# A change to a kernel

A Trainium2 kernel in raw Bass. Each change is traced through the code before it is run; then its result is given, and at the end why.

## The inputs

From the reference program:

~~~python
kernel_name = 'mk_conv_preact_d1_conv_nchw128_r4_928f8c'
_drawn_inputs = setup_inputs
def setup_inputs(seed: int=0):
    np.random.seed(seed)
    _w = jnp.asarray
    def _rec_inputs():
        import jax
        import jax.numpy as jnp
        _gk = jax.random.key(seed)
        x = -7.109e-05 + 0.9999 * jax.random.normal(jax.random.fold_in(_gk, 1), (8, 32, 64, 64), jnp.float32)
        return x
    x = _rec_inputs()
    def _L0_conv_setup():
        import jax, jax.numpy as jnp
        import numpy as np
        B, C, H, W = (8, 32, 64, 64)
        KERNELS = [1, 3, 5]
        def _dwconv(x, w, k):
            return jax.lax.conv_general_dilated(x, w, window_strides=(1, 1), padding=[(k // 2, k // 2), (k // 2, k // 2)], dimension_numbers=('NCHW', 'OIHW', 'NCHW'), feature_group_count=x.shape[1])
        key = jax.random.key(seed)
        ks = jax.random.split(key, 5)
        x = jax.random.normal(ks[0], (B, C, H, W), jnp.float32)
        w1 = jax.random.normal(ks[1], (4 * C, 1, 1, 1), jnp.float32) * 0.2
        w3 = jax.random.normal(ks[2], (4 * C, 1, 3, 3), jnp.float32) * 0.1
        w5 = jax.random.normal(ks[3], (4 * C, 1, 5, 5), jnp.float32) * 0.05
        w_proj = jax.random.normal(ks[4], (4 * C, 12 * C, 1, 1), jnp.float32) * 0.02
        return {'x': x, 'w1': w1, 'w3': w3, 'w5': w5, 'w_proj': w_proj}
    _L0_conv_all = _L0_conv_setup()
    _L0_conv_in = {k: v for k, v in _L0_conv_all.items() if k in ('w1', 'w3', 'w5', 'w_proj')}
    del _L0_conv_all
    return {'x': x, 'L0_conv_w1': _L0_conv_in['w1'], 'L0_conv_w3': _L0_conv_in['w3'], 'L0_conv_w5': _L0_conv_in['w5'], 'L0_conv_w_proj': _L0_conv_in['w_proj']}
def setup_inputs(seed=0):
    import zlib
    import numpy as np
    out = dict(_drawn_inputs(seed))
    spreads = {}
    factors = {}
    for name, (base, spread) in spreads.items():
        noise = np.random.default_rng([zlib.crc32(name.encode()), seed]).standard_normal(out[name].shape)
        drawn = base * np.exp(spread * noise) if base else spread * noise
        out[name] = jnp.asarray(drawn.astype(out[name].dtype))
    for name, factor in factors.items():
        out[name] = (out[name] * factor).astype(out[name].dtype)
    return out
~~~

## The kernel

This version passes the check below.

~~~python
from contextlib import ExitStack
import concourse.bass as bass
from concourse import mybir
ALU = mybir.AluOpType
ACT = mybir.ActivationFunctionType
F32 = mybir.dt.float32
F32R = mybir.dt.float32r
B, C, H, W = 8, 32, 64, 64
PH, PW = H // 2, W // 2
P = 4 * C
HALF = P // 2
PAIRS = B // 2
EPS = 1e-5
BANK_ROWS = 512 // PW
BANKS = PH // BANK_ROWS
PITCH = PW + 2
G_ROWS = PH + 4
G_SIZE = G_ROWS * PITCH + 4
S_SIZE = PH * PITCH + 4
INNER = [(0, 0)] + [(dy, dx) for dy in (-1, 0, 1) for dx in (-1, 0, 1) if (dy, dx) != (0, 0)]
PE_RING = []
POOL_TAPS = [(0, 2), (-2, -2), (-2, 2), (2, -2), (2, 2)]
RING = [(dy, dx) for dy in range(-2, 3) for dx in range(-2, 3) if max(abs(dy), abs(dx)) == 2]
DVE_FIRST, DVE_LAST = (0, -2), (0, -2)
_rest = [t for t in RING if t not in PE_RING + POOL_TAPS + [DVE_FIRST]]
DVE_TAPS = [DVE_FIRST] + _rest
PE_TAPS = INNER + PE_RING
N_INNER, N_PE, N_DVE = len(INNER), len(PE_TAPS), len(DVE_TAPS)
N_PROD = len(POOL_TAPS) - 1
PROD_SIZE = max((PH - abs(dy)) * (PW - abs(dx)) for dy, dx in POOL_TAPS[1:])
N_PADS = 7
N_STEP = N_DVE - 1
def w5_col(tap):
    return (tap[0] + 2) * 5 + tap[1] + 2
W3_AT, W1_AT = 25, 34
N_COEF = 35
def w3_col(tap):
    return W3_AT + (tap[0] + 1) * 3 + tap[1] + 1
def span(d, lo, hi):
    return max(lo, -d), min(hi, PH - d)
def build(nc, x, w1, w3, w5, wp, out):
    with ExitStack() as ctx:
        def sb(name, shape, dt):
            return ctx.enter_context(nc.sbuf_tensor(name, shape, dt))
        def ps(name, shape):
            return ctx.enter_context(nc.psum_tensor(name, shape, F32))
        def sem(name):
            return ctx.enter_context(nc.semaphore(name))
        X = sb("X", [P, PAIRS, PH, W], F32)
        Y = sb("Y", [P, PH, PW, 2], F32)
        G = sb("G", [P, B, G_SIZE], F32)
        HI = sb("HI", [P, 2, S_SIZE], F32R)
        LO = sb("LO", [P, 2, S_SIZE], F32R)
        PSUMED = sb("POOLSUM", [P, 2, PH, PW], F32)
        PROD = sb("PROD", [P, 2, N_PROD, PROD_SIZE], F32)
        F = sb("F", [P, 2, PH * PW], F32)
        wp_sb = sb("wp_sb", [P, 3 * P], F32)
        w_sb = sb("w_sb", [P, N_COEF], F32)
        coef = sb("coef", [P, N_COEF], F32)
        wpT = sb("wpT", [P, 3, P], F32)
        weff = sb("weff", [P, N_PE, P], F32)
        whi = sb("whi", [P, N_PE, P], F32R)
        wlo = sb("wlo", [P, N_PE, P], F32R)
        ident = sb("ident", [P, P], F32)
        ident_ph = sb("ident_ph", [P, P], F32)
        wp_ph = sb("wp_ph", [P, 3, P], F32)
        avg = sb("avg", [P, P], F32)
        mhalf = sb("mhalf", [P, PAIRS], F32)
        st = sb("st", [P, PAIRS, 4, 6], F32)
        agg = sb("agg", [P, PAIRS, 2], F32)
        dev = sb("dev", [P, PAIRS], F32)
        dev2 = sb("dev2", [P, PAIRS], F32)
        vare = sb("vare", [P, PAIRS], F32)
        rstd = sb("rstd", [P, PAIRS], F32)
        nbias = sb("nbias", [P, PAIRS], F32)
        YP = ps("YP", [P, 2, PH * PW])
        ACC = ps("ACC", [P, PH, PW])
        WT_PS = ps("WT_PS", [P, 512])
        SMALL = ps("SMALL", [P, 512])
        COEF_PS = SMALL[:, 0:N_COEF]
        COMB = SMALL[:, 40:40 + 2 * PAIRS].rearrange("p (t s) -> p t s", s=2)
        x_loaded = [sem(f"x_loaded{t}") for t in range(PAIRS)]
        x_top = sem("x_top")
        wp_loaded, w_loaded = sem("wp_loaded"), sem("w_loaded")
        const_step, pads_zero = sem("const_step"), sem("pads_zero")
        permuted = sem("permuted")
        wt_ready, coef_ready = sem("wt_ready"), sem("coef_ready")
        wpT_ready, coef_copied = sem("wpT_ready"), sem("coef_copied")
        w5_scaled, weff_step = sem("w5_scaled"), sem("weff_step")
        whi_ready, wlo_ready = sem("whi_ready"), sem("wlo_ready")
        bn_done, agg_done, comb_done = sem("bn_done"), sem("agg_done"), sem("comb_done")
        stat_step, rstd_done, stats_ready = sem("stat_step"), sem("rstd_done"), sem("stats_ready")
        stat_step_in = sem("stat_step_in")
        g_ready, hi_ready, lo_ready = sem("g_ready"), sem("hi_ready"), sem("lo_ready")
        first_prod, prod_ready, prod_added = sem("first_prod"), sem("prod_ready"), sem("prod_added")
        acc_step, acc0_done, f_ready = sem("acc_step"), sem("acc0_done"), sem("f_ready")
        inner_done, conv_done, y_copied = sem("inner_done"), sem("conv_done"), sem("y_copied")
        row_added, last_added, stored = sem("row_added"), sem("last_added"), sem("stored")
        def image(tile, b, at, rows):
            size = rows * PITCH
            return tile[:, bass.ds(b, 1), at:at + size].rearrange("p b (r c) -> p (b r) c", c=PITCH)
        def g_image(b):
            return image(G, b, 2 * PITCH, PH)[:, :, 2:PITCH]
        def g_tap(b, tap, full=False):
            dy, dx = tap
            v = image(G, b, (2 + dy) * PITCH + 2 + dx, PH)[:, :, 0:PW]
            (r0, r1), (c0, c1) = ((0, PH), (0, PW)) if full else (span(dy, 0, PH), span(dx, 0, PW))
            return v[:, r0:r1, c0:c1]
        def part(tile, tap):
            (r0, r1), (c0, c1) = span(tap[0], 0, PH), span(tap[1], 0, PW)
            return tile[:, r0:r1, c0:c1]
        def prod(par, k):
            (r0, r1), (c0, c1) = span(POOL_TAPS[k + 1][0], 0, PH), span(POOL_TAPS[k + 1][1], 0, PW)
            return PROD[:, par, k, 0:(r1 - r0) * (c1 - c0)].rearrange("p (r c) -> p r c", c=c1 - c0)
        def s_image(tile, b):
            return image(tile, b, 0, PH)[:, :, 2:PITCH]
        def of5(tap):
            return coef[:, w5_col(tap):w5_col(tap) + 1]
        block = ctx.enter_context(nc.Block())
        def load_x(eng, t, s, r0, r1):
            for par in range(2):
                for i in range(2):
                    p0 = HALF * par + C * i
                    src = x[2 * t + par].rearrange("c (h i) w -> i c h w", i=2)[i]
                    eng.dma_start(X[p0:p0 + C, t, r0:r1, :], src[:, r0:r1, :]).then_inc(s, 16)
        @block.sync
        def _(sp):
            load_x(sp, 0, x_top, 0, PH // 2)
            load_x(sp, 0, x_loaded[0], PH // 2, PH)
            for t in range(1, PAIRS):
                load_x(sp, t, x_loaded[t], 0, PH)
            def store(t, par, half):
                r0 = half * BANK_ROWS
                for i in range(2):
                    p0 = HALF * par + C * i
                    dst = out[bass.ds(2 * t + par, 1)].rearrange("b c (h i) w -> i (b c) h w", i=2)[i]
                    src = X[p0:p0 + C, bass.ds(t, 1), r0:r0 + BANK_ROWS, :].rearrange("p t h w -> p (t h) w")
                    sp.dma_start(dst[:, r0:r0 + BANK_ROWS, :], src).then_inc(stored, 16)
            with sp.Fori(0, PAIRS - 1) as t:
                for half in range(2):
                    sp.wait_ge(row_added, 2 * t + half + 2)
                    for par in range(2):
                        store(t, par, half)
            for half in range(2):
                sp.wait_ge(row_added, B - 2 + half + 2)
                store(PAIRS - 1, 0, half)
            for half in range(2):
                sp.wait_ge(last_added, 2 * half + 2)
                store(PAIRS - 1, 1, half)
            sp.wait_ge(stored, 16 * 2 * 2 * B)
        @block.gpsimd
        def _(pool):
            pool.memset(ident[:, :], 0.0).then_inc(const_step, 1)
            pool.memset(avg[:, :], 0.0).then_inc(const_step, 1)
            pool.wait_ge(const_step, 2)
            pool.affine_select(out=ident[:, :], in_=ident[:, :], compare_op=ALU.not_equal, fill=1.0,
                               base=0, pattern=[[-1, P]], channel_multiplier=1).then_inc(const_step, 1)
            pool.affine_select(out=avg[:, :], in_=avg[:, :], compare_op=ALU.not_equal, fill=0.5,
                               base=0, pattern=[[-1, P]], channel_multiplier=1).then_inc(const_step, 1)
            a = avg[:, :].rearrange("p (b i c) -> p b i c", b=2, i=2)
            for i in range(2):
                pool.wait_ge(const_step, 4 + i)
                pool.affine_select(out=a[:, :, i, :], in_=a[:, :, i, :], compare_op=ALU.not_equal, fill=0.5,
                                   base=-C * (1 - i), pattern=[[-HALF, 2], [-1, C]],
                                   channel_multiplier=1).then_inc(const_step, 1)
            pool.memset(mhalf[:, :], -0.5).then_inc(const_step, 1)
            for tile in (HI, LO):
                v = tile[:, :, 0:PH * PITCH].rearrange("p b (r c) -> p b r c", c=PITCH)
                pool.memset(v[:, :, :, 0:2].bitcast(F32), 0.0).then_inc(pads_zero, 1)
                pool.memset(tile[:, :, PH * PITCH:S_SIZE].bitcast(F32), 0.0).then_inc(pads_zero, 1)
            v = G[:, :, 0:G_ROWS * PITCH].rearrange("p b (r c) -> p b r c", c=PITCH)
            pool.memset(v[:, :, 2:PH + 2, 0:2], 0.0).then_inc(pads_zero, 1)
            pool.memset(G[:, :, 0:2 * PITCH], 0.0).then_inc(pads_zero, 1)
            pool.memset(G[:, :, (PH + 2) * PITCH:G_SIZE], 0.0).then_inc(pads_zero, 1)
            def zeros_there():
                pool.wait_ge(pads_zero, N_PADS)
            def inv_std(n, a, b):
                pool.wait_ge(const_step, 7)
                pool.wait_ge(stat_step, n)
                pool.tensor_tensor(rstd[:, a:b], vare[:, a:b], mhalf[:, a:b], ALU.pow).then_inc(rstd_done, 1)
            def prepare(b, par, first=False):
                pool.wait_ge(hi_ready, b + 1)
                if not first:
                    pool.wait_ge(inner_done, b - 1)
                zeros_there()
                pool.tensor_tensor(s_image(LO, par), g_image(b), s_image(HI, par).bitcast(F32),
                                   ALU.subtract).then_inc(lo_ready, 1)
                pool.wait_ge(first_prod, b + 1)
                for k in range(N_PROD):
                    pool.wait_ge(prod_ready, N_PROD * b + k + 1)
                    if k > 0:
                        pool.wait_ge(prod_added, N_PROD * b + k)
                    dst = part(PSUMED[:, par, :, :], POOL_TAPS[k + 1])
                    pool.tensor_tensor(dst, dst, prod(par, k), ALU.add).then_inc(prod_added, 1)
            def residual(t, p1, half, need):
                r0 = half * BANK_ROWS
                pool.wait_ge(y_copied, need)
                zeros_there()
                xr = X[0:p1, bass.ds(t, 1), r0:r0 + BANK_ROWS, :].rearrange("p t h w -> p (t h w)")
                yr = Y[0:p1, r0:r0 + BANK_ROWS, :, :].rearrange("p h w j -> p (h w j)")
                pool.tensor_tensor(xr, xr, yr, ALU.add).then_inc(row_added, 1)
            pool.sem_inc(row_added, 1)
            inv_std(1, 0, 1)
            pool.wait_ge(whi_ready, 1)
            pool.tensor_tensor(wlo[:, :, :], weff[:, :, :], whi[:, :, :].bitcast(F32),
                               ALU.subtract).then_inc(wlo_ready, 1)
            prepare(0, 0, True)
            inv_std(2, 1, PAIRS)
            prepare(1, 1, True)
            prepare(2, 0)
            with pool.Fori(0, PAIRS - 2) as t:
                prepare(2 * t + 3, 1)
                for half in range(2):
                    residual(t, P, half, 4 * t + 4)
                prepare(2 * t + 4, 0)
            prepare(B - 1, 1)
            for half in range(2):
                residual(PAIRS - 2, P, half, 2 * (B - 2))
            for half in range(2):
                residual(PAIRS - 1, HALF, half, 2 * (B - 1))
        @block.scalar
        def _(act):
            act.dma_start(wp_sb[:, :], wp.rearrange("o c a b -> o (c a b)")).then_inc(wp_loaded, 16)
            act.dma_start(w_sb[:, 0:W3_AT], w5.rearrange("c a h w -> c (a h w)")).then_inc(w_loaded, 16)
            act.dma_start(w_sb[:, W3_AT:W1_AT], w3.rearrange("c a h w -> c (a h w)")).then_inc(w_loaded, 16)
            act.dma_start(w_sb[:, W1_AT:N_COEF], w1.rearrange("c a h w -> c (a h w)")).then_inc(w_loaded, 16)
            act.wait_ge(wt_ready, 1)
            for k in range(3):
                act.activation(wpT[:, k, :].rearrange("p (j i o) -> p j i o", j=2, i=2),
                               WT_PS[:, k * P:(k + 1) * P].rearrange("p (i j o) -> p j i o", j=2, i=2),
                               ACT.Copy).then_inc(wpT_ready, 1)
            act.wait_ge(wpT_ready, 3)
            act.wait_ge(coef_copied, 1)
            for n, tap in enumerate(PE_TAPS):
                act.activation(weff[:, n, :], wpT[:, 2, :], ACT.Copy, scale=of5(tap)).then_inc(w5_scaled, 1)
            def zeros_there():
                act.wait_ge(pads_zero, N_PADS)
            def normalise(b, par, t):
                p0 = HALF * par
                zeros_there()
                rows = X[p0:p0 + HALF, bass.ds(t, 1), :, :].rearrange("p t h (w j) -> p (t h) w j", j=2)
                for j in range(2):
                    act.activation(g_image(b)[HALF * j:HALF * (j + 1)], rows[:, :, :, j], ACT.Identity,
                                   bias=nbias[p0:p0 + HALF, bass.ds(t, 1)],
                                   scale=rstd[p0:p0 + HALF, bass.ds(t, 1)]).then_inc(g_ready, 1)
            def split(b, par, reused=True):
                if reused:
                    act.wait_ge(inner_done, b - 1)
                    act.wait_ge(prod_added, N_PROD * (b - 1))
                    act.wait_ge(f_ready, 1)
                    act.wait_ge(acc_step, N_STEP * (b - 2) + 1)
                act.wait_ge(g_ready, 2 * b + 2)
                zeros_there()
                first = (PSUMED[:, par, :, :], g_tap(b, POOL_TAPS[0], True))
                if reused:
                    act.activation(*first, ACT.Copy, scale=of5(POOL_TAPS[0])).then_inc(first_prod, 1)
                act.activation(s_image(HI, par), g_image(b), ACT.Copy).then_inc(hi_ready, 1)
                if not reused:
                    act.activation(*first, ACT.Copy, scale=of5(POOL_TAPS[0])).then_inc(first_prod, 1)
                for k in range(N_PROD):
                    act.activation(prod(par, k), g_tap(b, POOL_TAPS[k + 1]), ACT.Copy,
                                   scale=of5(POOL_TAPS[k + 1])).then_inc(prod_ready, 1)
            def copy_y(b, par, free=None):
                act.wait_ge(conv_done, b + 1)
                if free is not None:
                    act.wait_ge(row_added, free)
                for j in range(2):
                    act.activation(Y[HALF * par:HALF * (par + 1), :, :, j],
                                   YP[HALF * j:HALF * (j + 1), par, :].rearrange("p (h w) -> p h w", w=PW),
                                   ACT.Copy).then_inc(y_copied, 1)
            act.wait_ge(stats_ready, 1)
            normalise(0, 0, 0)
            split(0, 0, reused=False)
            normalise(1, 1, 0)
            split(1, 1, reused=False)
            act.wait_ge(stats_ready, 2)
            with act.Fori(0, PAIRS - 1) as t:
                normalise(2 * t + 2, 0, t + 1)
                split(2 * t + 2, 0)
                copy_y(2 * t, 0, 2 * t + 1)
                normalise(2 * t + 3, 1, t + 1)
                split(2 * t + 3, 1)
                copy_y(2 * t + 1, 1)
            copy_y(B - 2, 0, B - 1)
        @block.vector
        def _(dve):
            def permute(dst, src):
                dve.tensor_copy(dst.rearrange("p (j i c) -> p j i c", j=2, i=2),
                                src.rearrange("p (i j c) -> p j i c", i=2, j=2)).then_inc(permuted, 1)
            dve.wait_ge(const_step, 4)
            permute(ident_ph[:, :], ident[:, :])
            dve.wait_ge(wp_loaded, 16)
            for k in range(3):
                permute(wp_ph[:, k, :], wp_sb[:, k * P:(k + 1) * P])
            dve.wait_ge(coef_ready, 1)
            dve.tensor_copy(coef[:, :], COEF_PS).then_inc(coef_copied, 1)
            def bn(t):
                for q in range(4):
                    if t == 0 and q == 0:
                        dve.wait_ge(x_top, 64)
                    elif t == 0 and q == 2 or q == 0:
                        dve.wait_ge(x_loaded[t], 64)
                    rows = X[:, t, q * PH // 4:(q + 1) * PH // 4, :].rearrange("p h w -> p (h w)")
                    dve.bn_stats(st[:, t, q, :], rows).then_inc(bn_done, 1)
            def aggregate(t):
                dve.wait_ge(bn_done, 4 * t + 4)
                dve.bn_aggr(agg[:, t, :], st[:, t, :, :].rearrange("p q s -> p (q s)")).then_inc(agg_done, 1)
            def variance(n, a, b):
                dve.wait_ge(comb_done, n)
                dve.tensor_tensor(dev[:, a:b], agg[:, a:b, 0], COMB[:, a:b, 0], ALU.subtract).then_inc(stat_step_in, 1)
                dve.wait_ge(stat_step_in, 2 * n - 1)
                dve.tensor_tensor(dev2[:, a:b], dev[:, a:b], dev[:, a:b], ALU.mult).then_inc(stat_step_in, 1)
                dve.wait_ge(stat_step_in, 2 * n)
                dve.scalar_tensor_tensor(vare[:, a:b], dev2[:, a:b], EPS, COMB[:, a:b, 1],
                                         ALU.add, ALU.add).then_inc(stat_step, 1)
            def bias(n, a, b):
                dve.wait_ge(rstd_done, n)
                dve.scalar_tensor_tensor(nbias[:, a:b], COMB[:, a:b, 0], -1.0, rstd[:, a:b],
                                         ALU.mult, ALU.mult).then_inc(stats_ready, 1)
            def add_w3(*taps):
                for n in taps:
                    dve.wait_ge(w5_scaled, n + 1)
                    dve.scalar_tensor_tensor(weff[:, n, :], wpT[:, 1, :], coef[:, w3_col(INNER[n]):w3_col(INNER[n]) + 1],
                                             weff[:, n, :], ALU.mult, ALU.add).then_inc(weff_step, 1)
            dve.wait_ge(wpT_ready, 3)
            dve.wait_ge(coef_copied, 1)
            add_w3(0, 1, 2)
            bn(0)
            aggregate(0)
            add_w3(3, 4)
            variance(1, 0, 1)
            add_w3(5, 6)
            bias(1, 0, 1)
            add_w3(7, 8)
            dve.scalar_tensor_tensor(weff[:, 0, :], wpT[:, 0, :], coef[:, W1_AT:W1_AT + 1],
                                     weff[:, 0, :], ALU.mult, ALU.add).then_inc(weff_step, 1)
            dve.wait_ge(weff_step, N_INNER + 1)
            dve.wait_ge(w5_scaled, N_PE)
            dve.tensor_copy(whi[:, :, :], weff[:, :, :]).then_inc(whi_ready, 1)
            def chain_step(b, par, k, first=False):
                tap = DVE_TAPS[k]
                if k == 0:
                    dve.wait_ge(g_ready, 2 * b + 2)
                    if first:
                        dve.tensor_scalar(ACC[:, :, :], g_tap(b, tap, True), of5(tap), None,
                                          ALU.mult).then_inc(acc_step, 1)
                        return
                    dve.wait_ge(f_ready, b)
                    dve.wait_ge(prod_added, N_PROD * (b + 1))
                    dve.scalar_tensor_tensor(ACC[:, :, :], g_tap(b, tap, True), of5(tap), PSUMED[:, par, :, :],
                                             ALU.mult, ALU.add).then_inc(acc_step, 1)
                    return
                dve.wait_ge(acc_step, N_STEP * b + k)
                if k < N_STEP:
                    dve.scalar_tensor_tensor(part(ACC, tap), g_tap(b, tap), of5(tap), part(ACC, tap),
                                             ALU.mult, ALU.add).then_inc(acc_step, 1)
                elif first:
                    dve.scalar_tensor_tensor(part(ACC, tap), g_tap(b, tap), of5(tap), part(ACC, tap),
                                             ALU.mult, ALU.add).then_inc(acc0_done, 1)
                    dve.wait_ge(acc0_done, 1)
                    dve.wait_ge(prod_added, N_PROD)
                    dve.tensor_tensor(F[:, par, :].rearrange("p (h w) -> p h w", w=PW), ACC[:, :, :],
                                      PSUMED[:, par, :, :], ALU.add).then_inc(f_ready, 1)
                else:
                    dve.wait_ge(inner_done, b)
                    dve.scalar_tensor_tensor(F[:, par, :].rearrange("p (h w) -> p h w", w=PW),
                                             g_tap(b, tap, True), of5(tap), ACC[:, :, :],
                                             ALU.mult, ALU.add).then_inc(f_ready, 1)
            def chain(b, par):
                for k in range(N_DVE):
                    chain_step(b, par, k)
            between = {1: lambda: bn(1), 2: lambda: (aggregate(1), bn(2)), 3: lambda: (aggregate(2), bn(3)),
                       4: lambda: aggregate(3), 6: lambda: variance(2, 1, PAIRS), 7: lambda: bias(2, 1, PAIRS)}
            for k in range(N_DVE):
                chain_step(0, 0, k, True)
                if k in between:
                    between[k]()
            with dve.Fori(0, PAIRS - 1) as t:
                chain(2 * t + 1, 1)
                chain(2 * t + 2, 0)
            chain(B - 1, 1)
            dve.wait_ge(conv_done, B)
            for half in range(2):
                r0 = half * BANK_ROWS
                for j in range(2):
                    xr = X[HALF:P, PAIRS - 1, r0:r0 + BANK_ROWS, :].rearrange("p h (w j) -> p h w j", j=2)[:, :, :, j]
                    yr = YP[HALF * j:HALF * (j + 1), 1, r0 * PW:(r0 + BANK_ROWS) * PW].rearrange("p (h w) -> p h w", w=PW)
                    dve.tensor_tensor(xr, yr, xr, ALU.add).then_inc(last_added, 1)
        @block.tensor
        def _(pe):
            pe.wait_ge(const_step, 4)
            for k in range(3):
                pe.wait_ge(permuted, k + 2)
                mm = nc.tensor.transpose(WT_PS[:, k * P:(k + 1) * P], wp_ph[:, k, :], ident[:, :])
            mm.then_inc(wt_ready, 1)
            pe.wait_ge(w_loaded, 48)
            nc.tensor.matmul(COEF_PS, ident_ph[:, :], w_sb[:, :],
                             start=True, stop=True).then_inc(coef_ready, 1)
            def combine(n, a, b):
                pe.wait_ge(const_step, 6)
                pe.wait_ge(agg_done, b)
                nc.tensor.matmul(COMB[:, a:b, :].rearrange("p t s -> p (t s)"), avg[:, :],
                                 agg[:, a:b, :].rearrange("p t s -> p (t s)"),
                                 start=True, stop=True).then_inc(comb_done, 1)
            def tap_matmuls(par, n, w, tile, start=False):
                dy, dx = PE_TAPS[n]
                c0, c1 = (0, PW) if abs(dx) < 2 else span(dx, 0, PW)
                for bank in range(BANKS):
                    r0, r1 = span(dy, bank * BANK_ROWS, (bank + 1) * BANK_ROWS)
                    at = (r0 + dy) * PITCH + 2 + dx
                    src = image(tile, par, at, r1 - r0)[:, :, c0:c1]
                    dst = YP[:, par, r0 * PW:r1 * PW].rearrange("p (r c) -> p r c", c=PW)[:, :, c0:c1]
                    mm = nc.tensor.matmul(dst, w[:, n, :], src, start=start, stop=False, skip_group_check=True)
                return mm
            def high(b, par, first=False):
                pe.wait_ge(hi_ready, b + 1)
                if not first:
                    pe.wait_ge(y_copied, 2 * (b - 1))
                for n in range(N_PE):
                    tap_matmuls(par, n, whi, HI, start=(n == 0))
                if first and par == 0:
                    pe.wait_ge(wlo_ready, 1)
                for n in range(N_PE):
                    tap_matmuls(par, n, wlo, HI)
            def low(b, par):
                pe.wait_ge(lo_ready, b + 1)
                for n in range(N_PE):
                    mm = tap_matmuls(par, n, whi, LO)
                mm.then_inc(inner_done, 1)
            def ring(b, par):
                pe.wait_ge(f_ready, b + 1)
                for bank in range(BANKS):
                    cols = slice(bank * 512, (bank + 1) * 512)
                    mm = nc.tensor.matmul(YP[:, par, cols], wpT[:, 2, :], F[:, par, cols],
                                          start=False, stop=True, skip_group_check=True)
                mm.then_inc(conv_done, 1)
            combine(1, 0, 1)
            pe.wait_ge(whi_ready, 1)
            high(0, 0, True)
            combine(2, 1, PAIRS)
            low(0, 0)
            high(1, 1, True)
            ring(0, 0)
            low(1, 1)
            with pe.Fori(0, PAIRS - 1) as t:
                high(2 * t + 2, 0)
                ring(2 * t + 1, 1)
                low(2 * t + 2, 0)
                high(2 * t + 3, 1)
                ring(2 * t + 2, 0)
                low(2 * t + 3, 1)
            ring(B - 1, 1)
_INS = ["x", "L0_conv_w1", "L0_conv_w3", "L0_conv_w5", "L0_conv_w_proj"]
def kernel(**inputs):
    import numpy as _np
    import concourse.bacc as _bacc
    from concourse import mybir as _mybir
    from concourse.bass_utils import run_bass_kernel_spmd as _run
    nc = _bacc.Bacc("TRN2", target_bir_lowering=False, num_devices=1)
    arrays, args = {}, []
    for name in _INS:
        a = _np.ascontiguousarray(inputs[name])
        arrays[f"in_{name}_dram"] = a
        args.append(nc.dram_tensor(f"in_{name}_dram", a.shape, _mybir.dt.from_np(a.dtype), kind="ExternalInput").ap())
    args.append(nc.dram_tensor("out_dram", (B, C, H, W), F32, kind="ExternalOutput").ap())
    build(nc, *args)
    r = _run(nc, [arrays], core_ids=[0])
    return r.results[0]["out_dram"]
~~~

## The check

Each version is built for the chip and then run in the instruction-level simulator with its race detector on. The run must end, and the outputs must be finite and agree with the reference within bounds. A version can fail by a data race, a semaphore race, a deadlock, NaN or inf, wrong values, a read of memory that it has not written, or a refusal by the build. The simulator fills memory that was never written with NaN and refuses most reads of bytes that still belong to an earlier tile.

## Change 1, to the kernel above

~~~diff
--- before.py
+++ after.py
@@ -18,18 +18,21 @@
 G_SIZE = G_ROWS * PITCH + 4
 S_SIZE = PH * PITCH + 4
 INNER = [(0, 0)] + [(dy, dx) for dy in (-1, 0, 1) for dx in (-1, 0, 1) if (dy, dx) != (0, 0)]
-PE_RING = []
+RING = [(dy, dx) for dy in range(-2, 3) for dx in range(-2, 3) if max(abs(dy), abs(dx)) == 2]
 POOL_TAPS = [(0, 2), (-2, -2), (-2, 2), (2, -2), (2, 2)]
-RING = [(dy, dx) for dy in range(-2, 3) for dx in range(-2, 3) if max(abs(dy), abs(dx)) == 2]
-DVE_FIRST, DVE_LAST = (0, -2), (0, -2)
-_rest = [t for t in RING if t not in PE_RING + POOL_TAPS + [DVE_FIRST]]
-DVE_TAPS = [DVE_FIRST] + _rest
-PE_TAPS = INNER + PE_RING
-N_INNER, N_PE, N_DVE = len(INNER), len(PE_TAPS), len(DVE_TAPS)
+EXTRA = [(1, 2), (-1, 2), (1, -2)]
+EXTRA_OF = {0: EXTRA, B - 1: EXTRA}
+DVE_FIRST = (0, -2)
+DVE_OF = [[DVE_FIRST] + [t for t in RING if t not in POOL_TAPS + EXTRA_OF.get(b, []) + [DVE_FIRST]]
+          for b in range(B)]
+PE_TAPS = INNER + EXTRA
+N_INNER, N_PE = len(INNER), len(PE_TAPS)
 N_PROD = len(POOL_TAPS) - 1
 PROD_SIZE = max((PH - abs(dy)) * (PW - abs(dx)) for dy, dx in POOL_TAPS[1:])
 N_PADS = 7
-N_STEP = N_DVE - 1
+SLOTS = 4
+def steps_before(b):
+    return sum(len(DVE_OF[n]) - 1 for n in range(b))
 def w5_col(tap):
     return (tap[0] + 2) * 5 + tap[1] + 2
 W3_AT, W1_AT = 25, 34
@@ -48,10 +51,10 @@
             return ctx.enter_context(nc.semaphore(name))
         X = sb("X", [P, PAIRS, PH, W], F32)
         Y = sb("Y", [P, PH, PW, 2], F32)
-        G = sb("G", [P, B, G_SIZE], F32)
-        HI = sb("HI", [P, 2, S_SIZE], F32R)
-        LO = sb("LO", [P, 2, S_SIZE], F32R)
-        PSUMED = sb("POOLSUM", [P, 2, PH, PW], F32)
+        G = sb("G", [P, SLOTS, G_SIZE], F32)
+        HI = sb("HI", [P, SLOTS, S_SIZE], F32R)
+        LO = sb("LO", [P, SLOTS, S_SIZE], F32R)
+        RING_SUM = sb("RING_SUM", [P, 2, PH, PW], F32)
         PROD = sb("PROD", [P, 2, N_PROD, PROD_SIZE], F32)
         F = sb("F", [P, 2, PH * PW], F32)
         wp_sb = sb("wp_sb", [P, 3 * P], F32)
@@ -98,7 +101,7 @@
         row_added, last_added, stored = sem("row_added"), sem("last_added"), sem("stored")
         def image(tile, b, at, rows):
             size = rows * PITCH
-            return tile[:, bass.ds(b, 1), at:at + size].rearrange("p b (r c) -> p (b r) c", c=PITCH)
+            return tile[:, b % SLOTS, at:at + size].rearrange("p (r c) -> p r c", c=PITCH)
         def g_image(b):
             return image(G, b, 2 * PITCH, PH)[:, :, 2:PITCH]
         def g_tap(b, tap, full=False):
@@ -109,9 +112,9 @@
         def part(tile, tap):
             (r0, r1), (c0, c1) = span(tap[0], 0, PH), span(tap[1], 0, PW)
             return tile[:, r0:r1, c0:c1]
-        def prod(par, k):
+        def prod(b, k):
             (r0, r1), (c0, c1) = span(POOL_TAPS[k + 1][0], 0, PH), span(POOL_TAPS[k + 1][1], 0, PW)
-            return PROD[:, par, k, 0:(r1 - r0) * (c1 - c0)].rearrange("p (r c) -> p r c", c=c1 - c0)
+            return PROD[:, b % 2, k, 0:(r1 - r0) * (c1 - c0)].rearrange("p (r c) -> p r c", c=c1 - c0)
         def s_image(tile, b):
             return image(tile, b, 0, PH)[:, :, 2:PITCH]
         def of5(tap):
@@ -133,16 +136,16 @@
                 r0 = half * BANK_ROWS
                 for i in range(2):
                     p0 = HALF * par + C * i
-                    dst = out[bass.ds(2 * t + par, 1)].rearrange("b c (h i) w -> i (b c) h w", i=2)[i]
-                    src = X[p0:p0 + C, bass.ds(t, 1), r0:r0 + BANK_ROWS, :].rearrange("p t h w -> p (t h) w")
+                    dst = out[2 * t + par].rearrange("c (h i) w -> i c h w", i=2)[i]
+                    src = X[p0:p0 + C, t, r0:r0 + BANK_ROWS, :]
                     sp.dma_start(dst[:, r0:r0 + BANK_ROWS, :], src).then_inc(stored, 16)
-            with sp.Fori(0, PAIRS - 1) as t:
+            for t in range(PAIRS - 1):
                 for half in range(2):
-                    sp.wait_ge(row_added, 2 * t + half + 2)
+                    sp.wait_ge(row_added, 2 * t + half + 1)
                     for par in range(2):
                         store(t, par, half)
             for half in range(2):
-                sp.wait_ge(row_added, B - 2 + half + 2)
+                sp.wait_ge(row_added, B - 2 + half + 1)
                 store(PAIRS - 1, 0, half)
             for half in range(2):
                 sp.wait_ge(last_added, 2 * half + 2)
@@ -172,52 +175,45 @@
             pool.memset(v[:, :, 2:PH + 2, 0:2], 0.0).then_inc(pads_zero, 1)
             pool.memset(G[:, :, 0:2 * PITCH], 0.0).then_inc(pads_zero, 1)
             pool.memset(G[:, :, (PH + 2) * PITCH:G_SIZE], 0.0).then_inc(pads_zero, 1)
-            def zeros_there():
-                pool.wait_ge(pads_zero, N_PADS)
             def inv_std(n, a, b):
                 pool.wait_ge(const_step, 7)
                 pool.wait_ge(stat_step, n)
                 pool.tensor_tensor(rstd[:, a:b], vare[:, a:b], mhalf[:, a:b], ALU.pow).then_inc(rstd_done, 1)
-            def prepare(b, par, first=False):
+            def sum_ring(b):
                 pool.wait_ge(hi_ready, b + 1)
-                if not first:
-                    pool.wait_ge(inner_done, b - 1)
-                zeros_there()
-                pool.tensor_tensor(s_image(LO, par), g_image(b), s_image(HI, par).bitcast(F32),
+                if b >= SLOTS:
+                    pool.wait_ge(inner_done, b - SLOTS + 1)
+                pool.tensor_tensor(s_image(LO, b), g_image(b), s_image(HI, b).bitcast(F32),
                                    ALU.subtract).then_inc(lo_ready, 1)
                 pool.wait_ge(first_prod, b + 1)
                 for k in range(N_PROD):
                     pool.wait_ge(prod_ready, N_PROD * b + k + 1)
                     if k > 0:
                         pool.wait_ge(prod_added, N_PROD * b + k)
-                    dst = part(PSUMED[:, par, :, :], POOL_TAPS[k + 1])
-                    pool.tensor_tensor(dst, dst, prod(par, k), ALU.add).then_inc(prod_added, 1)
-            def residual(t, p1, half, need):
-                r0 = half * BANK_ROWS
-                pool.wait_ge(y_copied, need)
-                zeros_there()
-                xr = X[0:p1, bass.ds(t, 1), r0:r0 + BANK_ROWS, :].rearrange("p t h w -> p (t h w)")
-                yr = Y[0:p1, r0:r0 + BANK_ROWS, :, :].rearrange("p h w j -> p (h w j)")
-                pool.tensor_tensor(xr, xr, yr, ALU.add).then_inc(row_added, 1)
-            pool.sem_inc(row_added, 1)
+                    dst = part(RING_SUM[:, b % 2, :, :], POOL_TAPS[k + 1])
+                    pool.tensor_tensor(dst, dst, prod(b, k), ALU.add).then_inc(prod_added, 1)
+            def add_x(t, images=2):
+                for half in range(2):
+                    rows = slice(half * BANK_ROWS, (half + 1) * BANK_ROWS)
+                    pool.wait_ge(y_copied, 2 * (2 * t + images))
+                    xr = X[0:HALF * images, t, rows, :].rearrange("p h w -> p (h w)")
+                    yr = Y[0:HALF * images, rows, :, :].rearrange("p h w j -> p (h w j)")
+                    pool.tensor_tensor(xr, xr, yr, ALU.add).then_inc(row_added, 1)
+            def low_matrices(n0, n1, n):
+                pool.wait_ge(whi_ready, n)
+                pool.tensor_tensor(wlo[:, n0:n1, :], weff[:, n0:n1, :], whi[:, n0:n1, :].bitcast(F32),
+                                   ALU.subtract).then_inc(wlo_ready, 1)
             inv_std(1, 0, 1)
-            pool.wait_ge(whi_ready, 1)
-            pool.tensor_tensor(wlo[:, :, :], weff[:, :, :], whi[:, :, :].bitcast(F32),
-                               ALU.subtract).then_inc(wlo_ready, 1)
-            prepare(0, 0, True)
+            low_matrices(0, N_INNER, 1)
+            sum_ring(0)
+            low_matrices(N_INNER, N_PE, 2)
             inv_std(2, 1, PAIRS)
-            prepare(1, 1, True)
-            prepare(2, 0)
-            with pool.Fori(0, PAIRS - 2) as t:
-                prepare(2 * t + 3, 1)
-                for half in range(2):
-                    residual(t, P, half, 4 * t + 4)
-                prepare(2 * t + 4, 0)
-            prepare(B - 1, 1)
-            for half in range(2):
-                residual(PAIRS - 2, P, half, 2 * (B - 2))
-            for half in range(2):
-                residual(PAIRS - 1, HALF, half, 2 * (B - 1))
+            for b in range(1, B):
+                sum_ring(b)
+                if b >= 4 and b % 2 == 0:
+                    add_x(b // 2 - 2)
+            add_x(PAIRS - 2)
+            add_x(PAIRS - 1, 1)
         @block.scalar
         def _(act):
             act.dma_start(wp_sb[:, :], wp.rearrange("o c a b -> o (c a b)")).then_inc(wp_loaded, 16)
@@ -231,57 +227,64 @@
                                ACT.Copy).then_inc(wpT_ready, 1)
             act.wait_ge(wpT_ready, 3)
             act.wait_ge(coef_copied, 1)
-            for n, tap in enumerate(PE_TAPS):
-                act.activation(weff[:, n, :], wpT[:, 2, :], ACT.Copy, scale=of5(tap)).then_inc(w5_scaled, 1)
-            def zeros_there():
-                act.wait_ge(pads_zero, N_PADS)
-            def normalise(b, par, t):
-                p0 = HALF * par
-                zeros_there()
-                rows = X[p0:p0 + HALF, bass.ds(t, 1), :, :].rearrange("p t h (w j) -> p (t h) w j", j=2)
+            def scale_w5(n0, n1):
+                for n in range(n0, n1):
+                    act.activation(weff[:, n, :], wpT[:, 2, :], ACT.Copy,
+                                   scale=of5(PE_TAPS[n])).then_inc(w5_scaled, 1)
+            scale_w5(0, N_INNER)
+            def normalise(b):
+                if b >= SLOTS:
+                    act.wait_ge(f_ready, b - SLOTS + 1)
+                    act.wait_ge(lo_ready, b - SLOTS + 1)
+                t, p0 = b // 2, HALF * (b % 2)
+                rows = X[p0:p0 + HALF, t, :, :].rearrange("p h (w j) -> p h w j", j=2)
                 for j in range(2):
                     act.activation(g_image(b)[HALF * j:HALF * (j + 1)], rows[:, :, :, j], ACT.Identity,
-                                   bias=nbias[p0:p0 + HALF, bass.ds(t, 1)],
-                                   scale=rstd[p0:p0 + HALF, bass.ds(t, 1)]).then_inc(g_ready, 1)
-            def split(b, par, reused=True):
-                if reused:
-                    act.wait_ge(inner_done, b - 1)
+                                   bias=nbias[p0:p0 + HALF, t:t + 1],
+                                   scale=rstd[p0:p0 + HALF, t:t + 1]).then_inc(g_ready, 1)
+            def split(b):
+                act.wait_ge(g_ready, 2 * b + 2)
+                if b >= SLOTS:
+                    act.wait_ge(inner_done, b - SLOTS + 1)
+                act.activation(s_image(HI, b), g_image(b), ACT.Copy).then_inc(hi_ready, 1)
+            def products(b):
+                if b == 2:
+                    act.wait_ge(f_ready, 1)
+                elif b > 2:
+                    act.wait_ge(acc_step, steps_before(b - 2) + 1)
+                if b >= 2:
                     act.wait_ge(prod_added, N_PROD * (b - 1))
-                    act.wait_ge(f_ready, 1)
-                    act.wait_ge(acc_step, N_STEP * (b - 2) + 1)
-                act.wait_ge(g_ready, 2 * b + 2)
-                zeros_there()
-                first = (PSUMED[:, par, :, :], g_tap(b, POOL_TAPS[0], True))
-                if reused:
-                    act.activation(*first, ACT.Copy, scale=of5(POOL_TAPS[0])).then_inc(first_prod, 1)
-                act.activation(s_image(HI, par), g_image(b), ACT.Copy).then_inc(hi_ready, 1)
-                if not reused:
-                    act.activation(*first, ACT.Copy, scale=of5(POOL_TAPS[0])).then_inc(first_prod, 1)
+                act.activation(RING_SUM[:, b % 2, :, :], g_tap(b, POOL_TAPS[0], True), ACT.Copy,
+                               scale=of5(POOL_TAPS[0])).then_inc(first_prod, 1)
                 for k in range(N_PROD):
-                    act.activation(prod(par, k), g_tap(b, POOL_TAPS[k + 1]), ACT.Copy,
+                    act.activation(prod(b, k), g_tap(b, POOL_TAPS[k + 1]), ACT.Copy,
                                    scale=of5(POOL_TAPS[k + 1])).then_inc(prod_ready, 1)
-            def copy_y(b, par, free=None):
+            def copy_y(b):
                 act.wait_ge(conv_done, b + 1)
-                if free is not None:
-                    act.wait_ge(row_added, free)
+                if b >= 2:
+                    act.wait_ge(row_added, 2 * (b // 2))
+                p0 = HALF * (b % 2)
                 for j in range(2):
-                    act.activation(Y[HALF * par:HALF * (par + 1), :, :, j],
-                                   YP[HALF * j:HALF * (j + 1), par, :].rearrange("p (h w) -> p h w", w=PW),
+                    act.activation(Y[p0:p0 + HALF, :, :, j],
+                                   YP[HALF * j:HALF * (j + 1), b % 2, :].rearrange("p (h w) -> p h w", w=PW),
                                    ACT.Copy).then_inc(y_copied, 1)
+            act.wait_ge(pads_zero, N_PADS)
             act.wait_ge(stats_ready, 1)
-            normalise(0, 0, 0)
-            split(0, 0, reused=False)
-            normalise(1, 1, 0)
-            split(1, 1, reused=False)
-            act.wait_ge(stats_ready, 2)
-            with act.Fori(0, PAIRS - 1) as t:
-                normalise(2 * t + 2, 0, t + 1)
-                split(2 * t + 2, 0)
-                copy_y(2 * t, 0, 2 * t + 1)
-                normalise(2 * t + 3, 1, t + 1)
-                split(2 * t + 3, 1)
-                copy_y(2 * t + 1, 1)
-            copy_y(B - 2, 0, B - 1)
+            normalise(0)
+            split(0)
+            products(0)
+            scale_w5(N_INNER, N_PE)
+            act.wait_ge(w5_scaled, N_PE)
+            act.activation(whi[:, N_INNER:N_PE, :], weff[:, N_INNER:N_PE, :], ACT.Copy).then_inc(whi_ready, 1)
+            for b in range(1, B):
+                if b == 2:
+                    act.wait_ge(stats_ready, 2)
+                normalise(b)
+                split(b)
+                products(b)
+                if b >= 2:
+                    copy_y(b - 2)
+            copy_y(B - 2)
         @block.vector
         def _(dve):
             def permute(dst, src):
@@ -335,50 +338,42 @@
             dve.scalar_tensor_tensor(weff[:, 0, :], wpT[:, 0, :], coef[:, W1_AT:W1_AT + 1],
                                      weff[:, 0, :], ALU.mult, ALU.add).then_inc(weff_step, 1)
             dve.wait_ge(weff_step, N_INNER + 1)
-            dve.wait_ge(w5_scaled, N_PE)
-            dve.tensor_copy(whi[:, :, :], weff[:, :, :]).then_inc(whi_ready, 1)
-            def chain_step(b, par, k, first=False):
-                tap = DVE_TAPS[k]
-                if k == 0:
-                    dve.wait_ge(g_ready, 2 * b + 2)
-                    if first:
-                        dve.tensor_scalar(ACC[:, :, :], g_tap(b, tap, True), of5(tap), None,
-                                          ALU.mult).then_inc(acc_step, 1)
-                        return
+            dve.tensor_copy(whi[:, 0:N_INNER, :], weff[:, 0:N_INNER, :]).then_inc(whi_ready, 1)
+            def add_tap(b, k):
+                tap, last = DVE_OF[b][k], len(DVE_OF[b]) - 1
+                steps, f_image = steps_before(b), F[:, b % 2, :].rearrange("p (h w) -> p h w", w=PW)
+                if k > 0:
+                    dve.wait_ge(acc_step, steps + k)
+                if k == 0 and b == 0:
+                    dve.wait_ge(g_ready, 2)
+                    dve.tensor_scalar(ACC[:, :, :], g_tap(b, tap, True), of5(tap), None,
+                                      ALU.mult).then_inc(acc_step, 1)
+                elif k == 0:
                     dve.wait_ge(f_ready, b)
                     dve.wait_ge(prod_added, N_PROD * (b + 1))
-                    dve.scalar_tensor_tensor(ACC[:, :, :], g_tap(b, tap, True), of5(tap), PSUMED[:, par, :, :],
+                    dve.scalar_tensor_tensor(ACC[:, :, :], g_tap(b, tap, True), of5(tap), RING_SUM[:, b % 2, :, :],
                                              ALU.mult, ALU.add).then_inc(acc_step, 1)
-                    return
-                dve.wait_ge(acc_step, N_STEP * b + k)
-                if k < N_STEP:
+                elif k < last:
                     dve.scalar_tensor_tensor(part(ACC, tap), g_tap(b, tap), of5(tap), part(ACC, tap),
                                              ALU.mult, ALU.add).then_inc(acc_step, 1)
-                elif first:
+                elif b == 0:
                     dve.scalar_tensor_tensor(part(ACC, tap), g_tap(b, tap), of5(tap), part(ACC, tap),
                                              ALU.mult, ALU.add).then_inc(acc0_done, 1)
                     dve.wait_ge(acc0_done, 1)
                     dve.wait_ge(prod_added, N_PROD)
-                    dve.tensor_tensor(F[:, par, :].rearrange("p (h w) -> p h w", w=PW), ACC[:, :, :],
-                                      PSUMED[:, par, :, :], ALU.add).then_inc(f_ready, 1)
+                    dve.tensor_tensor(f_image, ACC[:, :, :], RING_SUM[:, 0, :, :], ALU.add).then_inc(f_ready, 1)
                 else:
-                    dve.wait_ge(inner_done, b)
-                    dve.scalar_tensor_tensor(F[:, par, :].rearrange("p (h w) -> p h w", w=PW),
-                                             g_tap(b, tap, True), of5(tap), ACC[:, :, :],
+                    if b >= 2:
+                        dve.wait_ge(conv_done, b - 1)
+                    dve.scalar_tensor_tensor(f_image, g_tap(b, tap, True), of5(tap), ACC[:, :, :],
                                              ALU.mult, ALU.add).then_inc(f_ready, 1)
-            def chain(b, par):
-                for k in range(N_DVE):
-                    chain_step(b, par, k)
             between = {1: lambda: bn(1), 2: lambda: (aggregate(1), bn(2)), 3: lambda: (aggregate(2), bn(3)),
-                       4: lambda: aggregate(3), 6: lambda: variance(2, 1, PAIRS), 7: lambda: bias(2, 1, PAIRS)}
-            for k in range(N_DVE):
-                chain_step(0, 0, k, True)
-                if k in between:
-                    between[k]()
-            with dve.Fori(0, PAIRS - 1) as t:
-                chain(2 * t + 1, 1)
-                chain(2 * t + 2, 0)
-            chain(B - 1, 1)
+                       4: lambda: aggregate(3), 5: lambda: variance(2, 1, PAIRS), 6: lambda: bias(2, 1, PAIRS)}
+            for b in range(B):
+                for k in range(len(DVE_OF[b])):
+                    add_tap(b, k)
+                    if b == 0 and k in between:
+                        between[k]()
             dve.wait_ge(conv_done, B)
             for half in range(2):
                 r0 = half * BANK_ROWS
@@ -402,54 +397,55 @@
                 nc.tensor.matmul(COMB[:, a:b, :].rearrange("p t s -> p (t s)"), avg[:, :],
                                  agg[:, a:b, :].rearrange("p t s -> p (t s)"),
                                  start=True, stop=True).then_inc(comb_done, 1)
-            def tap_matmuls(par, n, w, tile, start=False):
+            def tap_matmuls(b, n, w, tile, start=False):
                 dy, dx = PE_TAPS[n]
                 c0, c1 = (0, PW) if abs(dx) < 2 else span(dx, 0, PW)
                 for bank in range(BANKS):
                     r0, r1 = span(dy, bank * BANK_ROWS, (bank + 1) * BANK_ROWS)
-                    at = (r0 + dy) * PITCH + 2 + dx
-                    src = image(tile, par, at, r1 - r0)[:, :, c0:c1]
-                    dst = YP[:, par, r0 * PW:r1 * PW].rearrange("p (r c) -> p r c", c=PW)[:, :, c0:c1]
+                    src = image(tile, b, (r0 + dy) * PITCH + 2 + dx, r1 - r0)[:, :, c0:c1]
+                    dst = YP[:, b % 2, r0 * PW:r1 * PW].rearrange("p (r c) -> p r c", c=PW)[:, :, c0:c1]
                     mm = nc.tensor.matmul(dst, w[:, n, :], src, start=start, stop=False, skip_group_check=True)
                 return mm
-            def high(b, par, first=False):
+            def high(b):
                 pe.wait_ge(hi_ready, b + 1)
-                if not first:
+                if b >= 2:
                     pe.wait_ge(y_copied, 2 * (b - 1))
-                for n in range(N_PE):
-                    tap_matmuls(par, n, whi, HI, start=(n == 0))
-                if first and par == 0:
+                for n in range(N_INNER):
+                    tap_matmuls(b, n, whi, HI, start=(n == 0))
+                if b == 0:
                     pe.wait_ge(wlo_ready, 1)
-                for n in range(N_PE):
-                    tap_matmuls(par, n, wlo, HI)
-            def low(b, par):
+                for n in range(N_INNER):
+                    tap_matmuls(b, n, wlo, HI)
+            def low(b):
                 pe.wait_ge(lo_ready, b + 1)
-                for n in range(N_PE):
-                    mm = tap_matmuls(par, n, whi, LO)
+                for n in range(N_INNER):
+                    mm = tap_matmuls(b, n, whi, LO)
+                extra = EXTRA_OF.get(b, [])
+                if extra:
+                    pe.wait_ge(wlo_ready, 2)
+                for tap in extra:
+                    n = PE_TAPS.index(tap)
+                    tap_matmuls(b, n, whi, HI)
+                    tap_matmuls(b, n, wlo, HI)
+                    mm = tap_matmuls(b, n, whi, LO)
                 mm.then_inc(inner_done, 1)
-            def ring(b, par):
+            def ring(b):
                 pe.wait_ge(f_ready, b + 1)
                 for bank in range(BANKS):
                     cols = slice(bank * 512, (bank + 1) * 512)
-                    mm = nc.tensor.matmul(YP[:, par, cols], wpT[:, 2, :], F[:, par, cols],
+                    mm = nc.tensor.matmul(YP[:, b % 2, cols], wpT[:, 2, :], F[:, b % 2, cols],
                                           start=False, stop=True, skip_group_check=True)
                 mm.then_inc(conv_done, 1)
             combine(1, 0, 1)
             pe.wait_ge(whi_ready, 1)
-            high(0, 0, True)
-            combine(2, 1, PAIRS)
-            low(0, 0)
-            high(1, 1, True)
-            ring(0, 0)
-            low(1, 1)
-            with pe.Fori(0, PAIRS - 1) as t:
-                high(2 * t + 2, 0)
-                ring(2 * t + 1, 1)
-                low(2 * t + 2, 0)
-                high(2 * t + 3, 1)
-                ring(2 * t + 2, 0)
-                low(2 * t + 3, 1)
-            ring(B - 1, 1)
+            for b in range(B):
+                high(b)
+                if b == 0:
+                    combine(2, 1, PAIRS)
+                else:
+                    ring(b - 1)
+                low(b)
+            ring(B - 1)
 _INS = ["x", "L0_conv_w1", "L0_conv_w3", "L0_conv_w5", "L0_conv_w_proj"]
 def kernel(**inputs):
     import numpy as _np
~~~

### Trace

1. Hunks in order.
   - Constants: `EXTRA` (3 ring taps) goes to PE for b=0 and 7. `PE_TAPS` grows 9→12. `DVE_OF` and `steps_before` replace the fixed counts.
   - Buffers: `G` goes 8→4 slots and `HI`/`LO` 2→4. `PSUMED` becomes `RING_SUM`.
   - Helpers: `image` indexes `b % SLOTS`, `prod` indexes `b % 2`.
   - Stores: unrolled, with `row_added` thresholds one lower.
   - Pool: `zeros_there` and `sem_inc` are removed. `wlo` is built in two parts, on `whi_ready` 1 and 2. `add_x` replaces `residual`.
   - ACT: `weff` is scaled in two parts. ACT writes `whi[:, 9:12]` and increments `whi_ready`. There are new reuse waits and `products`, and `copy_y` is rewritten.
   - DVE: `whi[:, 0:9]` only, then `add_tap`. F waits on `conv_done`.
   - PE: the inner loop covers `N_INNER`, the extras sit in `low`, and the loops are unrolled.

2. Space, bytes per partition. X 32768, Y 8192, G 4·1228·4 = 19648, HI and LO 17472 each, RING_SUM 8192, PROD 28800, F 8192. The three weff-type tiles take 18432; the rest is about 7 KB. The sum is near 166 KB, well below the ≈208 KiB usable. PSUM is unchanged: YP 4 banks, ACC 2, two single banks.

3. Tap counts. RING has 16 taps, minus 5 pool taps. A middle image has 11 DVE taps, so `last`=10. Images 0 and 7 have 8, so `last`=7. `acc_step` rises by `last` per image, so `steps_before` = 0, 7, 17, 27, … Tap k waits for `steps + k`, which matches. For b=0, k runs 0..7 and `between` keys 1..6 all fire.

4. Extra tap geometry. For (1,2), bank 1: r=16..31, at = 17·34+4 = 582, 15 rows, end 1092 = `S_SIZE`. Columns 0..29 land on pitch columns 4..33. For (1,-2): at = 34·(r0+1) and columns 2..31, which is in range. For (-1,2), bank 0: r0=1, at=4. Outputs are at most 16·30 columns inside one bank. `start` is True only at n==0 in `high`, before the extras, so accumulation stands.

5. G reuse. `normalise(4)` waits `f_ready` 1 and `lo_ready` 1. DVE taps of image 0 end before `f_ready` 1, and Pool's subtract is covered by `lo_ready`. ACT's own product reads are covered because F(0) waits `prod_added` 4, which follows `prod_ready`. `normalise(7)` waits 4 and 4, covering image 3. Closed.

6. HI/LO reuse. `split(4)` waits `inner_done` 1, the last matmul of `low(0)`, extras included. The Trainium skill's TensorE page states that matmuls complete in program order, so the `high` reads are over too. Pool's LO write waits the same value. Pool's HI read is covered by `lo_ready` in `normalise`.

7. RING_SUM and PROD. `products(2)` waits `f_ready` 1 and `prod_added` 4. `products(3)` waits `acc_step` 8, i.e. k=0 of image 1, and `prod_added` 8. `products(7)` waits steps_before(5)+1 = 48, the k=0 of image 5. Each prior reader is covered.

8. F and YP. F(2) waits `conv_done` 1, so ring(0) has read slot 0. `high(2)` waits `y_copied` 2 before restarting YP slot 0. At the tail, DVE reads YP slot 1 after `conv_done` 8 while ACT reads slot 0, in different banks.

9. Y and stores. `add_x(0)` runs after `sum_ring(4)` and needs `y_copied` 4. ACT's `copy_y(2)` at b=4 needs `row_added` 2, and `products(4)` is issued before it, so `sum_ring(4)` can end. `copy_y(4)` at b=6 needs 4, from `add_x(1)`. `copy_y(6)` needs 6, from `add_x(2)`, which needs `y_copied` 12, reached at b=7. Store thresholds 1..8 match eight increments. No cycle here.

10. Removed pad waits. Pool's subtract has no pads wait, but `hi_ready` follows ACT's `wait_ge(pads_zero, N_PADS)`. PE and DVE inherit it through `hi_ready` and `g_ready`. Closed.

11. Startup cycle? PE `high(0)` needs `wlo_ready` 1, from Pool after `whi_ready` 1. Pool's second part needs `whi_ready` 2, from ACT after `products(0)`, which waits for no Pool work. `inv_std(2)` then follows, with `combine(2)` already issued after `high(0)`. Progress holds.

12. Who can meet `whi_ready` ≥ 1? Before, only DVE's single copy incremented it. Now there are two producers:
    - DVE: `dve.tensor_copy(whi[:, 0:N_INNER, :], ...).then_inc(whi_ready, 1)`
    - ACT: `act.activation(whi[:, N_INNER:N_PE, :], ...).then_inc(whi_ready, 1)`

    Two waits take value 1: Pool's `low_matrices(0, N_INNER, 1)` and PE's `pe.wait_ge(whi_ready, 1)`. Both intend DVE's half.

13. Is ACT's increment ordered after DVE's? ACT's waits before it are `wt_ready`, `wpT_ready`, `coef_copied`, `pads_zero`, `stats_ready` 1, `g_ready` 2 and `w5_scaled` 12. The last two are ACT's own. The only late DVE event is `stats_ready` 1, from `bias(1, 0, 1)`. DVE issues that before `add_w3(7, 8)`, the w1 addition and the whi copy. `split(0)` and `products(0)` at b=0 carry no reuse waits. Nothing orders ACT's increment after DVE's.

14. Consequence. If ACT arrives first, value 1 releases Pool and PE while `whi[:, 0:9]` is unwritten or being written. In likely timing DVE wins: a few short operations against two normalise passes, a split and five product passes. Values would then be right, but the wait is met by DVE's count only through timing. The waits of value 2 need both and are sound.

15. Do other semaphores share this fault? `wlo_ready` is Pool only, `w5_scaled` ACT only, `row_added` Pool only, `acc_step` and `f_ready` DVE only. `w_loaded` has three DMAs, but its wait takes the full 48. `whi_ready` alone mixes two engines with a partial threshold.

16. Legality of ACT's new write: an fp32 SBUF source to an F32R SBUF destination, the same kind as `split`'s HI write. Its `weff` inputs are complete after `w5_scaled` 12. No refusal is evident.

17. Weighing. Slot reuse, counts, space and progress close. The open fault is `whi_ready`: DVE and ACT increments are unordered and either can satisfy value 1. The possible data race on `whi` follows from it and needs an unlikely schedule. The ambiguous semaphore exists on every schedule, so a semaphore race is the expected first report.

Verdict before the run: it fails with a semaphore race (chance of passing: 9 in 100).

### Result

The version failed with a semaphore race.

~~~text
SemaphoreRace: Activation (I-320) increments semaphore 116:whi_ready from 1 to 2 and is not ordered after PE (I-713)'s wait for it >= 1, which can be met by DVE (I-483) (incremented it to 1) and also by this update: on hardware the wait may pass after either.
~~~

## Trying a fix

Steps 12 and 13 found this fault: Activation's I-320 raises whi_ready from 1 to 2, unordered with PE's I-713 wait >= 1, meant for DVE's I-483. Pool's first `low_matrices` wait has the same slip. A separate semaphore for Activation's matrices mends both.

~~~diff
--- before.py
+++ after.py
@@ -92,4 +92,5 @@
         w5_scaled, weff_step = sem("w5_scaled"), sem("weff_step")
         whi_ready, wlo_ready = sem("whi_ready"), sem("wlo_ready")
+        whi_extra_ready = sem("whi_extra_ready")
         bn_done, agg_done, comb_done = sem("bn_done"), sem("agg_done"), sem("comb_done")
         stat_step, rstd_done, stats_ready = sem("stat_step"), sem("rstd_done"), sem("stats_ready")
@@ -200,12 +201,12 @@
                     yr = Y[0:HALF * images, rows, :, :].rearrange("p h w j -> p (h w j)")
                     pool.tensor_tensor(xr, xr, yr, ALU.add).then_inc(row_added, 1)
-            def low_matrices(n0, n1, n):
-                pool.wait_ge(whi_ready, n)
+            def low_matrices(n0, n1, ready):
+                pool.wait_ge(ready, 1)
                 pool.tensor_tensor(wlo[:, n0:n1, :], weff[:, n0:n1, :], whi[:, n0:n1, :].bitcast(F32),
                                    ALU.subtract).then_inc(wlo_ready, 1)
             inv_std(1, 0, 1)
-            low_matrices(0, N_INNER, 1)
+            low_matrices(0, N_INNER, whi_ready)
             sum_ring(0)
-            low_matrices(N_INNER, N_PE, 2)
+            low_matrices(N_INNER, N_PE, whi_extra_ready)
             inv_std(2, 1, PAIRS)
             for b in range(1, B):
@@ -276,5 +277,5 @@
             scale_w5(N_INNER, N_PE)
             act.wait_ge(w5_scaled, N_PE)
-            act.activation(whi[:, N_INNER:N_PE, :], weff[:, N_INNER:N_PE, :], ACT.Copy).then_inc(whi_ready, 1)
+            act.activation(whi[:, N_INNER:N_PE, :], weff[:, N_INNER:N_PE, :], ACT.Copy).then_inc(whi_extra_ready, 1)
             for b in range(1, B):
                 if b == 2:
~~~

Each of the two semaphores now has one producer and one increment, so every wait for 1 names its half of `whi`. PE reaches the extra matrices through `wlo_ready` 2, which Pool raises after `whi_extra_ready` 1, so their order holds without another PE wait. One semaphore is added and no wait is made circular. The remaining risk is a second fault in slot reuse or the unrolled counts, hidden by the first report; recounting found none. Chance of passing: 90 in 100.

The patched version passed the check.

The run confirms that separate counts satisfy the check; the patched version was not run on a chip. The patch cures the fault. It gives up no overlap and no part of the change, only one more semaphore. No run tested the renaming at Pool apart from that at ACT. Another place would be an `act.wait_ge(whi_ready, 1)` before ACT's `whi` write, keeping the shared count but adding order.

## Why change 1 failed

For a wait for at least a count, an increment that it did not count is safe when ordered after the wait, or after the increments that the wait counted. Step 13 rules out the second. The first fails too: ACT's earlier waits reach only PE and Pool work issued before their waits for `whi_ready` 1. The message carries the rule's first half. Before the change, the count's single increment protected these lines.

Harm on a chip is possible but not shown (not run). The code permits PE and Pool to read `whi[:, 0:9]` early, but DVE has only a few short operations left while ACT has many passes, so DVE likely wins.

The trace in hindsight. The verdict before the run was right. Steps 12 and 13 decided it and hold. Step 13 shows that ACT's increment is not ordered after DVE's; the waits at PE and Pool had to be tested as well, since order after the wait would also have sufficed. The recount agrees: 12 PE taps, 166104 bytes per partition, `steps_before(5)` = 47, eight `row_added` increments.

Step 14's "In likely timing DVE wins" is an estimate. The message shows DVE first in the simulated run and does not say which comes first on a chip. That step also speaks of waits of value 2; there is only one, Pool's second `low_matrices` wait. The patched version's pass, under this check, supports the closures on slot reuse, progress, counts and ACT's F32R write, since those lines are unchanged but for the semaphore that ACT's `whi` write increments and Pool's second `low_matrices` waits on.

To carry over. When one producer's work is split between two engines, list every increment of its semaphore and ask of each wait below the full total which increments can meet it. Unless an uncounted increment that can help meet the wait in a counted one's place is ordered after the wait or after the increments that it counted, add such an order, raise the wait to the full total or give each engine's part its own semaphore.
